# A change to a kernel

A Trainium2 kernel in raw Bass. Each change is traced through the code before it is run; then its result is given, and at the end why.

## The inputs

From the reference program:

~~~python
kernel_name = 'mk_vit_tower_postln_d2_tok_img512_r4_dff23c'
~~~

The reference program's inputs, by name, type and shape:

~~~text
x: float32 [64, 3, 224, 224]
L0_tok_W: float32 [128, 2352]
L0_tok_b: float32 [128]
L0_tok_class_token: float32 [1, 128]
L0_tok_pos_embed: float32 [65, 128]
L0_attn_w_qkv: float32 [384, 128]
L0_attn_b_qkv: float32 [384]
L0_attn_w_pre: float32 [8, 8]
L0_attn_w_post: float32 [8, 8]
L0_attn_w_out: float32 [128, 128]
L0_attn_b_out: float32 [128]
L0_ffn_gate_weight: float32 [128, 16]
L0_ffn_w1: float32 [16, 128, 128]
L0_ffn_b1: float32 [16, 128]
L0_ffn_w2: float32 [16, 128, 128]
L0_ffn_b2: float32 [16, 128]
L1_attn_W_qkv: float32 [128, 384]
L1_attn_b_qkv: float32 [384]
L1_attn_W_out: float32 [128, 128]
L1_attn_b_out: float32 [128]
L1_attn_omega: float32 [128]
L1_attn_p_coeff: float32 [128, 16]
L1_attn_q_coeff: float32 [128, 16]
L1_attn_gamma: float32 [128, 16]
L1_attn_adaptive_weights: float32 [2]
L1_ffn_gate_w: float32 [1, 128, 8]
L1_ffn_experts: float32 [8, 128, 128]
~~~

## The kernel

This version passes the check below. Parts that the changes do not touch are left out, as marked.

~~~python
from contextlib import ExitStack
from collections import namedtuple
import numpy as np
import concourse.bass as bass
from concourse import mybir
F32 = mybir.dt.float32
U32 = mybir.dt.uint32
ALU = mybir.AluOpType
ACT = mybir.ActivationFunctionType
AX = mybir.AxisListType
P = 128
IMAGES, TOKENS, DIM, HEADS = 64, 65, 128, 8
HEAD = DIM // HEADS
GI = 4
GROUPS = IMAGES // GI
GT = GI * TOKENS
# ... lines 17 to 23 left out
BLOCKS = PATCHES // QB
HALF = P // 2
QH = HALF // HEADS
SLOTS = GI * BLOCKS + 1
# ... lines 28 to 30 left out
PAIR = 2 * HEAD
PADDED = GI * HEADS * PAIR
# ... lines 33 to 39 left out
    at, out = 0, {}
# ... lines 41 to 74 left out
def wait_past(eng, sem, n):
    if not isinstance(n, int) or n > 0:
        eng.wait_ge(sem, n)
def wide(ap, shape):
    return ap.broadcast_to(shape)
def spread_queries(nc, pool, g, qp, qt, weights, S, qb=QB):
    by_image = qp[:, :].rearrange("p (b t) -> p b t", b=GI)
# ... lines 82 to 92 left out
def scores_of_group(nc, g, banks, qt, kt, S, between=None):
# ... lines 94 to 110 left out
def shift_scores(nc, dve, g, banks, e, mx, S, steps_mixed, causal=None):
# ... lines 112 to 126 left out
def normalise(nc, dve, g, e, total, inv, S):
# ... lines 128 to 131 left out
    dve.wait_ge(S.inverted, g + 1)
    nc.vector.tensor_tensor(e[:, :, :], e[:, :, :], wide(inv[:, :].unsqueeze(2), [P, SLOTS, TOKENS]),
                            ALU.mult).then_inc(S.probs_ready, 1)
def exp_of_group(nc, act, g, e, S):
    for u, (s0, s1) in enumerate(UNITS):
        act.wait_ge(S.shifted, 3 * g + u + 1)
        nc.scalar.activation(e[:, s0:s1, :], e[:, s0:s1, :], ACT.Exp,
                             scale=HEAD ** -0.5).then_inc(S.exp_done, 1)
def values_of_group(nc, pe, g, e, mix, mix_last, mixbanks, lastbank, at, v, obank, S, turned):
# ... lines 141 to 144 left out
    def image(b):
        if b >= 2:
            pe.wait_ge(S.at_ready, 5 * g + b)
        bank = mixbanks[b % 2]
# ... lines 149 to 160 left out
    pe.wait_ge(S.probs_ready, g + 1)
    turn(lastbank, e[:, SLOTS - 1, :], mix_last).then_inc(S.mixed, 1)
# ... lines 163 to 207 left out
def save_heads(nc, act, g, bank, ot, S):
    act.wait_ge(S.av_done, g + 1)
    wait_past(act, S.y_done, g)
    nc.scalar.activation(ot[:, :], bank[:, 0:GT], ACT.Copy).then_inc(S.ot_ready, 1)
def cleared_later(nc, prefix, names):
    return namedtuple("Signals", names)(*(nc.alloc_semaphore(name=prefix + n) for n in names.split()))
def named_semaphores(ctx, nc, prefix, names):
    return namedtuple("Signals", names)(*(ctx.enter_context(nc.semaphore(prefix + n)) for n in names.split()))
ATTN = ("scores_done max_done shifted exp_done summed inverted probs_ready mixed at_ready av_done "
        "ot_ready y_done z_ready centred squared ")
def embed_and_attend(nc, A, R):
    with ExitStack() as ctx:
        def sb(name, shape, dt=F32):
            return ctx.enter_context(nc.sbuf_tensor("a_" + name, shape, dt))
        banks = [ctx.enter_context(nc.psum_tensor(f"a_bank{i}", [P, 512], F32)) for i in range(8)]
        S = R.first_layer = cleared_later(nc, "a_", ATTN + "mean_done var_done sd_ready inverse h_done setup x0 x1 embedded ht_ready q_done k_done v_done rope_a "
                  "rope_ka rope_swapped kt_ready q_sum qt_ready v_ready tail_done tok_saved log_saved feat_saved ht_saved zeroed wmade v_cleared data_in step kernel_done "
                  "gate_peak gate_shifted gate_exp gate_total gate_inverse gate_probs gate_turned gate_copied best_found place_found routed")
# ... lines 226 to 231 left out
        vs = [sb(f"vs{i}", [P, PADDED]) for i in range(2)]
        e = [sb(f"e{i}", [P, SLOTS, TOKENS]) for i in range(2)]
        mx, total, inv = sb("mx", [P, SLOTS]), sb("total", [P, SLOTS]), sb("inv", [P, SLOTS])
        at = sb("at", [P, GI, HEADS, TOKENS])
        ot, z, zc, sq, sd, rs, hw = (sb(n, [P, GT]) for n in ("ot", "z", "zc", "sq", "sd", "rs", "hw"))
# ... lines 237 to 256 left out
        block = ctx.enter_context(nc.Block())
        @block.sync
        def _(sp):
            sp.dma_start(R.data[:, :], A["data"]).then_inc(S.data_in, 16)
            sp.dma_start(w[:, 0:KT * DIM], A["tok_w"]).then_inc(S.wmade, 16)
            sp.dma_start(w[0:KREST, KT * DIM:], A["tok_w_rest"]).then_inc(S.wmade, 16)
            def load(g, p):
                sp.dma_start(x[p][:, 0:KT * GP], A["x"][g]).then_inc(x_sem[p], 16)
                sp.dma_start(x[p][0:KREST, KT * GP:], A["x_rest"][g]).then_inc(x_sem[p], 16)
            load(0, 0)
            sp.dma_start(R.tables[:, :], A["tables"]).then_inc(S.setup, 16)
            load(1, 1)
            for i in steps(sp, 0, GROUPS // 2 - 1):
                for p in range(2):
                    sp.wait_ge(S.embedded, 2 * i + p + 1)
                    load(2 * i + p + 2, p)
            sp.wait_ge(S.kernel_done, 1)
            sp.dma_start(R.lag_rows, wide(kernel[:, :].unsqueeze(1), [P, TOKENS, 2 * TOKENS - 1])).then_inc(R.lags_saved, 16)
            sp.wait_ge(S.routed, 2 * EARLY)
            rows = lambda a: a.rearrange("(g p) k -> p g k", p=HALF)[:, 0:EARLY, :]
            sp.dma_start(rows(R.places), R.early_place[:, :, :]).then_inc(R.early_saved, 16)
            sp.dma_start(rows(R.gates), R.early_best[:, :, :]).then_inc(R.early_saved, 16)
            sp.wait_ge(R.lags_saved, 16)
            sp.wait_ge(R.early_saved, 32)
        @block.tensor
        def _(pe):
# ... lines 283 to 304 left out
            def mean(g, bank=4):
                pe.wait_ge(S.z_ready, g + 1)
                product(bank, T("mean"), z[:, :]).then_inc(S.mean_done, 1)
            def var(g, bank=5):
                pe.wait_ge(S.squared, g + 1)
                product(bank, T("mean"), sq[:, :]).then_inc(S.var_done, 1)
            def output(g, bank):
                pe.wait_ge(S.ot_ready, g + 1)
                product(bank, D("wo"), ot[:, :]).then_inc(S.y_done, 1)
            def mix_last_rows(g, bank):
                pe.wait_ge(S.probs_ready, g + 1)
                nc.tensor.matmul(bank, e[g % 2][:, SLOTS - 1, :], mix_last[:, :], start=True, stop=True).then_inc(S.mixed, 1)
# ... lines 317 to 332 left out
            for g, i, p in pipeline(pe, 3, GROUPS - 2, 4):
# ... lines 334 to 343 left out
                if exists(g - 1):
                    pe.wait_ge(S.ot_ready, g)
                    product(5, D("wo"), ot[:, :]).then_inc(S.y_done, 1)
# ... lines 347 to 358 left out
                if exists(g):
                    wait_past(pe, S.sd_ready, g)
                    if exists(g + 1):
                        pe.wait_ge(S.shifted, 3 * g + 6)
# ... lines 363 to 365 left out
                    pe.wait_ge(S.probs_ready, g + 1)
# ... lines 367 to 382 left out
                if exists(g):
                    pe.wait_ge(S.at_ready, 9 * g + 9)
                    values_of_image(nc, 2, at, vs[p], banks[7])
                    values_of_image(nc, 3, at, vs[p], banks[7]).then_inc(S.av_done, 1)
# ... lines 387 to 411 left out
            values_of_image(nc, 3, at, vs[0], banks[7]).then_inc(S.av_done, 1)
            var(n - 2, 0)
            pe.wait_ge(S.shifted, 3 * n + 3)
# ... lines 415 to 429 left out
            values_of_image(nc, 3, at, vs[1], banks[7]).then_inc(S.av_done, 1)
# ... lines 431 to 440 left out
        def _(dve):
            late_zc = cosine[:, 0, :]
            by_image = lambda bank: banks[bank][:, 0:GT].rearrange("p (b t) -> p b t", b=GI)
            def tokens(g, p):
                dve.wait_ge(S.embedded, g + 1)
                wait_past(dve, S.ht_saved, g - 1)
                nc.vector.scalar_tensor_tensor(
                    out=ht[p][:, :, 1:], in0=banks[0][:, 0:GP].rearrange("p (b t) -> p b t", b=GI),
                    scalar=D("tok_b"), in1=wide(D("pos")[:, 1:].unsqueeze(1), [P, GI, PATCHES]),
                    op0=ALU.add, op1=ALU.mult).then_inc(S.ht_ready, 1)
# ... lines 451 to 458 left out
            def rotate_keys(g):
# ... lines 460 to 466 left out
                nc.vector.tensor_tensor(kt[:, :], cosine[:, 1, :], swapped[:, 1, :], ALU.add).then_inc(S.kt_ready, 1)
            def values(g, p, bank=values_bank):
                dve.wait_ge(S.v_done, g + 1)
                wait_past(dve, S.av_done, g - 1)
                nc.vector.tensor_tensor(
                    padded_heads(vs[p][0:TOKENS]).rearrange("t (b c) h d -> t b c h d", b=GI),
                    bank[0:TOKENS, :].rearrange("t (b c h d) -> t b c h d", b=GI, h=2, d=HEAD),
                    wide(D("bv", TOKENS).rearrange("t (c h d) -> t c h d", h=2, d=HEAD).unsqueeze(1),
                         [TOKENS, GI, HEADS // 2, 2, HEAD]), ALU.add).then_inc(S.v_ready, 1)
            def residual(g, bank=5):
                dve.wait_ge(S.y_done, g + 1)
                nc.vector.scalar_tensor_tensor(out=z[:, :], in0=banks[bank][:, 0:GT], scalar=D("bo"),
                                               in1=R.h_feat[:, g, :], op0=ALU.add, op1=ALU.add).then_inc(S.z_ready, 1)
            def centre(g, bank=4, zc=zc):
                dve.wait_ge(S.z_ready, g + 1)
                dve.wait_ge(S.mean_done, g + 1)
                nc.vector.tensor_tensor(zc[:, :], z[:, :], banks[bank][:, 0:GT], ALU.subtract).then_inc(S.centred, 1)
# ... lines 484 to 501 left out
            def normalise_gates(g, p):
                dve.wait_ge(S.gate_exp, g + 1)
                nc.vector.tensor_reduce(gate_sums[:, 1, :], gates[p][:, :, :], AX.X, ALU.add).then_inc(S.gate_total, 1)
# ... lines 505 to 513 left out
            def find_places(g, bank=turned_gates):
                dve.wait_ge(S.gate_turned, g + 1)
                nc.vector.tensor_copy(aff[:, :], bank).then_inc(S.gate_copied, 1)
# ... lines 517 to 537 left out
            dve.wait_ge(S.v_cleared, 2)
# ... lines 539 to 585 left out
        def _(act):
            def square(g, zc=zc):
                act.wait_ge(S.centred, g + 1)
                nc.scalar.activation(sq[:, :], zc[:, :], ACT.Square).then_inc(S.squared, 1)
            def root(g, bank=5):
                act.wait_ge(S.var_done, g + 1)
                nc.scalar.activation(sd[:, :], banks[bank][:, 0:GT], ACT.Sqrt, bias=R.eps[:, :]).then_inc(S.sd_ready, 1)
# ... lines 593 to 601 left out
            act.wait_ge(S.v_cleared, 3)
# ... lines 603 to 644 left out
        def _(pool):
            def queries(g):
                pool.wait_ge(S.rope_a, g + 1)
                pool.wait_ge(S.rope_swapped, g + 1)
                nc.gpsimd.tensor_tensor(qp[:, :], cosine[:, 0, :], swapped[:, 0, :], ALU.add).then_inc(S.q_sum, 1)
# ... lines 650 to 659 left out
            nc.gpsimd.memset(R.h_tok[HALF:, :, :], 0.0).then_inc(S.zeroed, 1)
            pool.wait_ge(S.zeroed, 2)
            for i in range(2):
                nc.gpsimd.memset(vs[i][:, :], 0.0).then_inc(S.v_cleared, 1)
            pool.wait_ge(S.v_cleared, 2)
            nc.gpsimd.memset(at[HALF:, :, :, :], 0.0).then_inc(S.v_cleared, 1)
            pool.wait_ge(S.v_cleared, 3)
# ... lines 667 to 674 left out
def average_kernel(nc, dve, R, A, then, S):
# ... lines 676 to 689 left out
    nc.vector.tensor_reduce(kernel[:, PATCHES:], powers[:, :, :], AX.X, ALU.add).then_inc(S.kernel_done, 1)
# ... lines 691 to 700 left out
def route_and_gather(nc, A, R, xin, weights):
    with ExitStack() as ctx:
        def sb(name, shape, dt=F32):
            return ctx.enter_context(nc.sbuf_tensor("r_" + name, shape, dt))
# ... lines 705 to 708 left out
        banks = [ctx.enter_context(nc.psum_tensor(f"r_bank{i}", [P, 512], F32)) for i in range(8)]
        S = named_semaphores(R.ctx, nc, "r_", "step shifted exp_done probs turned best saved loaded loaded_rest loaded_last read "
# ... lines 711 to 726 left out
        block = ctx.enter_context(nc.Block())
        @block.vector
        def _(dve):
# ... lines 730 to 736 left out
            nc.vector.tensor_tensor(logits, logits, over(peak), ALU.subtract).then_inc(S.shifted, 1)
# ... lines 738 to 741 left out
            dve.wait_ge(S.exp_done, 1)
# ... lines 743 to 777 left out
        def _(act):
            act.wait_ge(S.shifted, 1)
            nc.scalar.activation(flat, flat, ACT.Exp).then_inc(S.exp_done, 1)
            act.wait_ge(S.adapt, 2)
            nc.scalar.activation(small[:, 3:5], small[:, 1:3], ACT.Exp).then_inc(S.adapt, 1)
            for g in range(GROUPS):
                act.wait_ge(S.gathered, g + 1)
                nc.scalar.activation(xin[:, g, :, :].rearrange("p e (b k) -> p e b k", b=GI),
                                     banks[4 + g % 4][:, :].rearrange("p (b e k) -> p e b k", b=GI, e=EXPERTS0),
                                     ACT.Copy).then_inc(S.stored, 1)
        @block.tensor
        def _(pe):
            pe.wait_ge(S.bv_spread, 1)
            nc.tensor.matmul(banks[3][:, 0:DIM], T("ones"), wo_bv[:, :], start=True, stop=True).then_inc(S.value_bias, 1)
            pe.wait_ge(S.probs, 1)
            for t in range(TILES):
                mm = nc.tensor.transpose(banks[0][:, t * TOKENS:(t + 1) * TOKENS],
                                         flat[:, t * P:(t + 1) * P], ident)
            mm.then_inc(S.turned, 1)
            for g in range(GROUPS):
                pe.wait_ge(S.picked, g + 1)
                wait_past(pe, S.stored, g - 3)
                for b in range(GI):
                    mm = nc.tensor.matmul(banks[4 + g % 4][:, b * P:(b + 1) * P], R.h_tok[:, g, b * DIM:(b + 1) * DIM],
                                          pick[g % 4][:, b * P:(b + 1) * P], start=True, stop=True)
                mm.then_inc(S.gathered, 1)
            pe.wait_ge(S.read, 32)
            for n in range(2):
                mm = nc.tensor.transpose(banks[2][:, n * IMAGES:(n + 1) * IMAGES], rows[:, n, :],
                                         T("ident", IMAGES)[:, 0:IMAGES])
            mm.then_inc(S.turned, 1)
        @block.gpsimd
        def _(pool):
            for i in range(4):
                nc.gpsimd.memset(pick[i][HALF:, :], 0.0).then_inc(S.padded, 1)
        @block.sync
        def _(sp):
            flat_places = R.places.rearrange("(g n) k -> g (n k)", g=GROUPS)
            def load(n):
                first, end = PIECES[n]
                sp.dma_start(place_all[:, first:end, :], wide(flat_places[first:end].unsqueeze(0),
                                                              [TOKENS, end - first, GI * P])).then_inc(loads[n], 16)
            load(0)
            load(1)
            sp.dma_start(weights[:, 0, :, :], A["w1"].rearrange("d (e f) -> d e f", e=EXPERTS0)).then_inc(R.weights_in, 16)
            sp.dma_start(weights[:, 1, :, :], A["w2"].rearrange("d (e f) -> d e f", e=EXPERTS0)).then_inc(R.weights_in, 16)
            sp.wait_ge(S.best, TILES + 1)
            late_rows = lambda a: a[EARLY * GI * EXPERTS0:, :].rearrange("(t p) k -> p t k", p=P)
            sp.dma_start(late_rows(R.places), placef[:, :, :]).then_inc(S.saved, 16)
            sp.wait_ge(S.saved, 16)
            load(2)
            sp.dma_start(late_rows(R.gates), best[:, :, :]).then_inc(S.saved, 16)
            sp.wait_ge(S.saved, 32)
            sp.dma_start(rows[:, 0, :], R.places.rearrange("(b n) k -> b (n k)", b=IMAGES)).then_inc(S.read, 16)
            sp.dma_start(rows[:, 1, :], R.gates.rearrange("(b n) k -> b (n k)", b=IMAGES)).then_inc(S.read, 16)
            sp.wait_ge(S.read, 32)
            sp.wait_ge(S.loaded, 16)
            sp.wait_ge(S.loaded_rest, 16)
            sp.wait_ge(S.loaded_last, 16)
def run_experts(nc, A, R, xin, yout, weights, put):
    with ExitStack() as ctx:
        def sb(name, shape, dt=F32):
            return ctx.enter_context(nc.sbuf_tensor("f_" + name, shape, dt))
        N = GROUPS * GI * TOP
        banks = [ctx.enter_context(nc.psum_tensor(f"f_bank{i}", [P, 512], F32)) for i in range(8)]
        S = named_semaphores(R.ctx, nc, "f_", "first hidden second out_done equal")
# ... lines 844 to 849 left out
        block = ctx.enter_context(nc.Block())
        @block.tensor
        def _(pe):
            def first(e):
                wait_past(pe, S.hidden, e - 3)
                nc.tensor.matmul(banks[e % 4][:, :], weights[:, 0, e, :], xin[:, :, e, :], start=True,
                                 stop=True).then_inc(S.first, 1)
            def second(e):
                pe.wait_ge(S.hidden, e + 1)
                wait_past(pe, S.out_done, e - 3)
                nc.tensor.matmul(banks[4 + e % 4][:, :], weights[:, 1, e, :], hidden[e % 4][:, :], start=True,
                                 stop=True).then_inc(S.second, 1)
            pe.wait_ge(R.weights_in, 32)
            first(0)
            first(1)
            for e in range(EXPERTS0):
                if e + 2 < EXPERTS0:
                    first(e + 2)
                second(e)
        @block.scalar
        def _(act):
            for e in range(EXPERTS0):
                act.wait_ge(S.first, e + 1)
                wait_past(act, S.second, e - 3)
                nc.scalar.activation(hidden[e % 4][:, :], banks[e % 4][:, :], ACT.Gelu_apprx_tanh,
                                     bias=D("b1")[:, e:e + 1]).then_inc(S.hidden, 1)
        @block.vector
        def _(dve):
            def placing(g):
                nc.vector.tensor_tensor(put(g, g + 2), wide(iota, [P, 2, GI, TOKENS]), of_slots(R.place_of, g),
                                        ALU.is_equal).then_inc(S.equal, 1)
            for e in range(EARLY):
                placing(2 * e)
            for e in range(EXPERTS0):
                dve.wait_ge(S.second, e + 1)
                nc.vector.tensor_scalar(yout[:, :, :, e * TOP:(e + 1) * TOP],
                                        banks[4 + e % 4][:, :].rearrange("p (g b k) -> p g b k", g=GROUPS, b=GI),
                                        D("b2")[:, e:e + 1], None, ALU.add).then_inc(S.out_done, 1)
                if EARLY <= e < EXPERTS0 // 2:
                    placing(2 * e)
        @block.gpsimd
        def _(pool):
            for e in range(0, EXPERTS0, 2):
                pool.wait_ge(S.equal, e // 2 + 1)
                nc.gpsimd.tensor_tensor(put(e, e + 2), put(e, e + 2), of_slots(R.gate_of, e), ALU.mult)
def by_channel(R):
    return R.h_tok[:, :, :].rearrange("t g n -> t (g n)").rearrange("t (d i) -> t d i", i=IMAGES)
def scatter_and_norm(nc, A, R, yout, put, lags):
    with ExitStack() as ctx:
        def sb(name, shape, dt=F32):
            return ctx.enter_context(nc.sbuf_tensor("s_" + name, shape, dt))
        banks = [ctx.enter_context(nc.psum_tensor(f"s_bank{i}", [P, 512], F32)) for i in range(6)]
        S = named_semaphores(R.ctx, nc, "s_", "turned rows_ready scattered summed centred "
                  "squared var_ready sd_ready inverse h_done tail_done feat_saved")
        rows = [sb(f"yrows{i}", [P, GI * DIM]) for i in range(2)]
        sq = [sb(f"sq{i}", [TOKENS, GI, DIM]) for i in range(2)]
        zc = [sb(f"zc{i}", [TOKENS, GI, DIM]) for i in range(3)]
        total, var, sd, rs = ([sb(f"{n}{i}", [TOKENS, GI]) for i in range(3)]
                                          for n in ("total", "var", "sd", "rs"))
        T = lambda name, rows=P: R.tables[0:rows, TABLES[name][0]:TABLES[name][0] + TABLES[name][1]]
        tok = lambda n: by_channel(R)[0:TOKENS, :, GI * n:GI * (n + 1)].rearrange("t d b -> t b d")
        inside = lambda n: 0 <= n < GROUPS
        block = ctx.enter_context(nc.Block())
        @block.sync
        def _(sp):
            L = 2 * TOKENS - 1
            whole = R.lag_rows.rearrange("e s l -> e (s l)")
            view = whole[:, PATCHES:PATCHES + TOKENS * (L - 1)].rearrange("e (s t) -> s e t", t=L - 1)
            sp.dma_start(lags[0:TOKENS, :, :], view[:, :, 0:TOKENS]).then_inc(R.lags_in, 16)
            sp.dma_start(lags[TOKENS:, :, :], view[0:P - TOKENS, :, 0:TOKENS]).then_inc(R.lags_in, 16)
        @block.tensor
        def _(pe):
            def turn(n):
                wait_past(pe, S.rows_ready, n - 1)
                for b in range(GI):
                    mm = nc.tensor.transpose(banks[n % 2][:, b * DIM:(b + 1) * DIM], yout[:, n, b, :], T("ident"))
                mm.then_inc(S.turned, 1)
            def scatter(n):
                pe.wait_ge(S.rows_ready, n + 1)
                wait_past(pe, S.centred, n - 1)
                for b in range(GI):
                    here = banks[2 + n % 2][0:TOKENS, b * DIM:(b + 1) * DIM]
# ... lines 932 to 951 left out
        def _(dve):
            def centre(n):
                summed = banks[2 + n % 2][0:TOKENS, :].rearrange("t (b d) -> t b d", b=GI)
                dve.wait_ge(S.scattered, n + 1)
                nc.vector.tensor_reduce(total[n % 3][:, :], summed, AX.X, ALU.add).then_inc(S.summed, 1)
                dve.wait_ge(S.summed, n + 1)
                wait_past(dve, S.squared, n - 2)
                wait_past(dve, S.h_done, n - 2)
                nc.vector.scalar_tensor_tensor(out=zc[n % 3][:, :, :], in0=wide(total[n % 3][:, :].unsqueeze(2), [TOKENS, GI, DIM]),
                                               scalar=-1.0 / DIM, in1=summed, op0=ALU.mult, op1=ALU.add).then_inc(S.centred, 1)
# ... lines 962 to 965 left out
            def spread(n):
                dve.wait_ge(S.squared, n + 1)
                wait_past(dve, S.sd_ready, n - 2)
                nc.vector.tensor_reduce(var[n % 3][:, :], sq[n % 2][:, :, :], AX.X, ALU.add).then_inc(S.var_ready, 1)
            def save_features(n):
                dve.wait_ge(S.tail_done, n + 1)
                nc.vector.tensor_copy(R.h_feat[:, n, :], banks[4 + n % 2][:, 0:GT]).then_inc(S.feat_saved, 1)
# ... lines 973 to 982 left out
        def _(act):
# ... lines 984 to 992 left out
            def square(n):
                act.wait_ge(S.centred, n + 1)
                wait_past(act, S.var_ready, n - 1)
                nc.scalar.activation(sq[n % 2][:, :, :], zc[n % 3][:, :, :], ACT.Square).then_inc(S.squared, 1)
            def normalise(n):
                act.wait_ge(S.inverse, n + 1)
                for b in range(GI):
                    ins = nc.scalar.activation(tok(n)[:, b, :], zc[n % 3][:, b, :], ACT.Copy, scale=rs[n % 3][:, b:b + 1])
# ... lines 1001 to 1010 left out
        @block.gpsimd
        def _(pool):
            def based(n):
                pool.wait_ge(S.h_done, n + 1)
                nc.gpsimd.tensor_tensor(R.base[0:TOKENS, n, :].rearrange("t (b d) -> t b d", b=GI), tok(n),
                                        wide(R.bias1[0:TOKENS, :].unsqueeze(1), [TOKENS, GI, DIM]),
# ... lines 1017 to 1060 stand in the diff
        h = [sb(f"h1_{i}", [P, GT]) for i in range(2)]
# ... lines 1062 to 1073 stand in the diff
        T = lambda name, rows=P: R.tables[0:rows, TABLES[name][0]:TABLES[name][0] + TABLES[name][1]]
        turnbanks, ybank, obank = banks[0:2], banks[2], banks[3]
# ... lines 1076 to 1081 stand in the diff
        block = ctx.enter_context(nc.Block())
        @block.tensor
        def _(pe):
            def scores(g):
# ... lines 1086 to 1089 left out
                wait_past(pe, S.shifted, 3 * g)
                for b in range(GI):
                    cols = slice(b * TOKENS, (b + 1) * TOKENS)
                    for p in range(2):
                        for r in range(STRIPS):
                            rows = slice(32 * r, 32 * r + 32)
                            nc.tensor.matmul(sc[HALF * p:HALF * (p + 1), r, cols], qm[rows, p, b * TOKENS:b * TOKENS + PATCHES],
# ... lines 1097 to 1100 left out
                mm.then_inc(S.scores_done, 1)
            def queries_keys(g):
                nc.tensor.matmul(sc[:, 0, 0:GT], D("wq1"), R.h_feat[:, g, :], start=True, stop=True).then_inc(S.q_done, 1)
                nc.tensor.matmul(sc[:, 1, 0:GT], D("wk1"), R.h_feat[:, g, :], start=True, stop=True).then_inc(S.k_done, 1)
# ... lines 1105 to 1119 left out
            def turn_pair(g, p, n):
                for r in range(STRIPS):
                    for b in range(2):
                        for q in range(2):
                            rows = slice(HALF * q, HALF * (q + 1))
                            o = turnbanks[q][0:TOKENS, (b * STRIPS + r) * HALF:(b * STRIPS + r + 1) * HALF]
# ... lines 1126 to 1136 left out
                mm.then_inc(S.z_turned, 1)
            def gates(g):
                pe.wait_ge(S.zf_ready, g + 1)
                for b in range(GI):
# ... lines 1141 to 1151 stand in the diff
                    pe.wait_ge(S.probs_ready, 2 * g + 1)
                    wait_past(pe, S.at_ready, 5 * g)
                    turn_pair(g, p, 0)
                    wait_past(pe, S.ot_ready, g)
                    turn_last(g, p)
                if exists(g - 2):
                    gates(g - 2)
                if exists(g + 2):
# ... lines 1160 to 1168 stand in the diff
                    turn_pair(g, p, 1)
                    pe.wait_ge(S.at_ready, 5 * g + 3)
                    pe.wait_ge(S.v_ready, g + 1)
                    values_of_image(nc, 0, at, vs[p], obank)
                    values_of_image(nc, 1, at, vs[p], obank)
                if exists(g - 1):
                    output(g - 1)
                if exists(g):
                    pe.wait_ge(S.at_ready, 5 * g + 5)
                    values_of_image(nc, 2, at, vs[p], obank)
                    values_of_image(nc, 3, at, vs[p], obank).then_inc(S.av_done, 1)
        @block.vector
        def _(dve):
            def mask(g, n, e):
                raw = sc[:, :, 2 * n * TOKENS:(2 * n + 2) * TOKENS].rearrange("p r (b j) -> p r b j", b=2)
                nc.vector.tensor_tensor(e[:, units[n], :].rearrange("p (r b) j -> p r b j", b=2), raw,
                                        wide(T("causal").unsqueeze(1).unsqueeze(1), [P, STRIPS, 2, TOKENS]),
                                        ALU.mult).then_inc(S.masked, 1)
            def peaks(g, n, e):
                dve.wait_ge(S.masked, 2 * g + n + 1)
                nc.vector.tensor_reduce(mx[:, units[n]], e[:, units[n], :], AX.X, ALU.max).then_inc(S.max_done, 1)
            def shift(g, n, e):
                part = e[:, units[n], :]
                dve.wait_ge(S.max_done, 3 * g + 2 * n + 1)
                nc.vector.tensor_tensor(part, part, wide(mx[:, units[n]].unsqueeze(2), [P, UNIT, TOKENS]),
                                        ALU.subtract).then_inc(S.shifted, 1)
            def peak_of_last(g):
                nc.vector.tensor_reduce(mx[:, LAST:LAST + 1], last_scores, AX.X, ALU.max).then_inc(S.max_done, 1)
            def shift_last(g, e):
                dve.wait_ge(S.max_done, 3 * g + 2)
                nc.vector.tensor_scalar(e[:, LAST, :], last_scores, mx[:, LAST:LAST + 1], None, ALU.subtract).then_inc(S.shifted, 1)
            def invert(g, n, e):
                dve.wait_ge(S.exp_done, 2 * g + n + 1)
                wait_past(dve, S.probs_ready, 2 * g - 1 + n)
                nc.vector.tensor_reduce(total[:, parts[n]], e[:, parts[n], :], AX.X, ALU.add).then_inc(S.summed, 1)
                dve.wait_ge(S.summed, 2 * g + n + 1)
                nc.vector.reciprocal(inv[:, parts[n]], total[:, parts[n]]).then_inc(S.inverted, 1)
            def residual(g):
# ... lines 1207 to 1209 left out
                nc.vector.scalar_tensor_tensor(out=z[:, :, :].rearrange("t b d -> t (b d)"), in0=ybank[0:TOKENS, :],
                                               scalar=R.blend[0:TOKENS, 0:1], in1=R.base[0:TOKENS, g, :],
                                               op0=ALU.mult, op1=ALU.add).then_inc(S.z_ready, 1)
            def total_of_rows(g):
                dve.wait_ge(S.z_ready, g + 1)
                wait_past(dve, S.mean_scaled, g)
                nc.vector.tensor_reduce(sums[:, :], z[:, :, :], AX.X, ALU.add).then_inc(S.sum_done, 1)
# ... lines 1217 to 1222 stand in the diff
                    wait_past(dve, S.turned, 3 * g)
                    mask(g + 1, 0, e[1 - p])
                    mask(g + 1, 1, e[1 - p])
                    peaks(g + 1, 0, e[1 - p])
                    peak_of_last(g + 1)
                    shift(g + 1, 0, e[1 - p])
# ... lines 1229 to 1240 stand in the diff
                act.wait_ge(S.shifted, 3 * g + n + 2)
                nc.scalar.activation(e[:, parts[n], :], e[:, parts[n], :], ACT.Exp, scale=HEAD ** -0.5).then_inc(S.exp_done, 1)
            def queries_keys(g):
                act.wait_ge(S.q_done, g + 1)
                wait_past(act, S.scores_done, g)
                wait_past(act, S.last_ready, g)
                for p in range(2):
                    nc.scalar.activation(qm[:, p, :], sc[:, 0, 0:GT], ACT.Identity, bias=parity_bias[:, p:p + 1],
                                         scale=T("parity")[:, p:p + 1]).then_inc(S.q_ready, 1)
                act.wait_ge(S.k_done, g + 1)
                nc.scalar.activation(kt[:, :], sc[:, 1, 0:GT], ACT.Identity, bias=D("bk1")).then_inc(S.kt_ready, 1)
            def save_pair(g, n):
                act.wait_ge(S.turned, 3 * g + 2 * n + 1)
                wait_past(act, S.av_done, g)
                for q in range(2):
                    own = at[0:TOKENS, 2 * n:2 * n + 2, q:HEADS:2, 0:PATCHES]
                    nc.scalar.activation(own, turnbanks[q][0:TOKENS, :].rearrange("t (b r i) -> t b r i", b=2, r=STRIPS),
                                         ACT.Copy).then_inc(S.at_ready, 1)
            def save_last(g):
                act.wait_ge(S.turned, 3 * g + 2)
                nc.scalar.activation(at[0:TOKENS, :, :, PATCHES], lastbank.rearrange("t (b r h) -> t b r h", b=GI, h=HEADS)[:, :, 0, :],
                                     ACT.Copy).then_inc(S.at_ready, 1)
            def save_values(g, p):
                act.wait_ge(S.v_done, g + 1)
                wait_past(act, S.av_done, g - 1)
                nc.scalar.activation(padded_heads(vs[p][0:TOKENS]), sc[0:TOKENS, 2, :].rearrange("t (n h d) -> t n h d", h=2, d=HEAD),
                                     ACT.Copy).then_inc(S.v_ready, 1)
            def average(g):
                act.wait_ge(S.sum_done, g + 1)
                wait_past(act, S.centred, g)
                nc.scalar.activation(means[:, :], sums[:, :], ACT.Copy, scale=1.0 / DIM).then_inc(S.mean_scaled, 1)
            def save_rows(g):
                act.wait_ge(S.z_turned, g + 1)
                wait_past(act, S.gates_done, g)
                nc.scalar.activation(zf[:, :], ybank[:, 0:GT], ACT.Copy, scale=SMALL).then_inc(S.zf_ready, 1)
            def squares(g):
                act.wait_ge(S.centred, g + 1)
                wait_past(act, S.squared, GI * g)
                for b in range(GI):
                    nc.scalar.activation(sq[:, b, :], base[:, g, b, :], ACT.Square, scale=SMALL,
                                         accum_out=R.var[:, bass.ds(GI * g + b, 1)]).then_inc(S.squared, 1)
# ... lines 1282 to 1288 stand in the diff
                    save_rows(g - 2)
                if exists(g):
                    save_pair(g, 0)
                    save_last(g)
# ... lines 1293 to 1295 left out
                    queries_keys(g + 2)
                if exists(g + 1):
                    exponent(g + 1, 0, e[1 - p])
                if exists(g):
# ... lines 1300 to 1305 stand in the diff
                if exists(g):
                    save_heads(nc, act, g, obank, ot, S)
                if exists(g - 2):
                    squares(g - 2)
        @block.gpsimd
        def _(pool):
# ... lines 1312 to 1314 left out
            def last_queries(g):
                pool.wait_ge(S.q_ready, 2 * (g + 1))
                wait_past(pool, S.scores_done, g)
# ... lines 1318 to 1322 left out
            def normalise(g, n, e):
                part, size = parts[n], UNIT + 1 - n
                pool.wait_ge(S.inverted, 2 * g + n + 1)
                nc.gpsimd.tensor_tensor(e[:, part, :], e[:, part, :], wide(inv[:, part].unsqueeze(2), [P, size, TOKENS]),
                                        ALU.mult).then_inc(S.probs_ready, 1)
            def centre(g):
# ... lines 1329 to 1339 stand in the diff
                if exists(g + 1):
                    normalise(g + 1, 0, e[1 - p])
                if exists(g - 1):
                    centre(g - 1)
                if exists(g + 1):
# ... lines 1345 to 1350 stand in the diff
            return ctx.enter_context(nc.sbuf_tensor("e_" + name, shape, dt))
        ITERS = 8
        E = EXPERTS1
        SL = E * TOP
        LISTS = P // E
        banks = [ctx.enter_context(nc.psum_tensor(f"e_bank{i}", [P, 512], F32)) for i in range(6)]
        S = named_semaphores(R.ctx, nc, "e_", "step col_sum col_done turned listed listing lists chosen everyone index "
                  "got turned2 x_ready y_done y_ready turned3 gated mixed squared root scattered weights "
                              "prepared roots scales root_turned root_rows root_saved plain stored0 stored1 rescaled")
        var, fin, rstd, rstd2, sd = (sb(n, [TOKENS, IMAGES]) for n in ("var", "fin", "rstd", "rstd2", "sd"))
        eps, sd_rows = sb("eps_small", [TOKENS, 1]), sb("sd_rows", [IMAGES, TOKENS])
        plain = [sb(f"plain{i}", [TOKENS, GI, DIM]) for i in range(2)]
        base = R.base[0:TOKENS, :, :].rearrange("t g (b d) -> t g b d", b=GI)
# ... lines 1364 to 1366 left out
        colsum, rowsum, cinv, rinv = sb("colsum", [TOKENS, E]), sb("rowsum", [TOKENS, IMAGES]), sb("cinv", [TOKENS, E]), sb("rinv", [TOKENS, IMAGES])
        final = sb("final", [TOKENS, GI, LISTS, E])
        cand = sb("cand", [P, GT])
# ... lines 1370 to 1373 left out
        at, hit = sb("at_slot", [SL, 1]), sb("hit", [SL, P])
        mine = sb("mine", [SL, 2])
        alone = sb("alone", [SL, SL])
        same, before = sb("same", [SL, SL]), sb("before", [SL, SL])
# ... lines 1378 to 1382 left out
        z, sq, res = sb("z_rows", [SL, DIM]), sb("sq_rows", [SL, DIM]), sb("res", [SL, DIM])
# ... lines 1384 to 1386 left out
        block = ctx.enter_context(nc.Block())
        @block.vector
        def _(dve):
# ... lines 1390 to 1415 left out
            for it in range(ITERS):
                nc.vector.tensor_reduce(colsum[:, :], gates.rearrange("t b e -> t e b"), AX.X, ALU.add).then_inc(S.col_sum, 1)
# ... lines 1418 to 1484 left out
        def _(pe):
            pe.wait_ge(S.roots, 2)
            nc.tensor.transpose(banks[5][0:IMAGES, 0:TOKENS], sd[:, :], T("ident", TOKENS)[:, 0:TOKENS]).then_inc(S.root_turned, 1)
# ... lines 1488 to 1517 left out
        def _(act):
            act.wait_ge(S.prepared, 2)
            nc.scalar.activation(sd[:, :], var[:, :], ACT.Sqrt, bias=eps[:, :]).then_inc(S.roots, 1)
            act.wait_ge(S.prepared, 3)
            nc.scalar.activation(sd[:, :], var[:, :], ACT.Sqrt, bias=R.eps[0:TOKENS, :]).then_inc(S.roots, 1)
            act.wait_ge(S.root_turned, 1)
            nc.scalar.activation(sd_rows[:, :], banks[5][0:IMAGES, 0:TOKENS], ACT.Copy).then_inc(S.root_rows, 1)
            act.wait_ge(S.scales, 1)
            for i in steps(act, 0, GROUPS // 2):
                for p in range(2):
                    g = 2 * i + p
                    wait_past(act, stored[p], 16 * i)
                    for b in range(GI):
                        nc.scalar.activation(plain[p][:, b, :], base[:, g, b, :], ACT.Copy,
                                             scale=rstd2[:, bass.ds(GI * g + b, 1)]).then_inc(S.plain, 1)
            act.wait_ge(S.squared, 1)
            nc.scalar.activation(s1[:, 4:5], s1[:, 3:4], ACT.Sqrt, bias=R.eps[0:SL, :]).then_inc(S.root, 1)
        @block.sync
        def _(sp):
            sp.dma_start(experts[:, :], A["experts"]).then_inc(S.weights, 16)
            sp.wait_ge(S.root_rows, 1)
            sp.dma_start(R.roots.rearrange("(b t) n -> b (t n)", b=IMAGES), sd_rows[:, :]).then_inc(S.root_saved, 16)
            for i in steps(sp, 0, GROUPS // 2):
                for p in range(2):
                    sp.wait_ge(S.plain, GI * (2 * i + p + 1))
                    sp.dma_start(outs[2 * i + p], plain[p][:, :, :]).then_inc(stored[p], 16)
        @block.gpsimd
        def _(pool):
            for p in range(2):
                pool.wait_ge(stored[p], 16 * (GROUPS // 2))
            pool.wait_ge(S.root_saved, 16)
            pool.wait_ge(S.index, 1)
            rows = out.rearrange("b t d -> (b t) d")
            nc.gpsimd.indirect_dma_start(sd_x[:, :], None, R.roots, bass.IndirectOffsetOnAxis(ap=take[:, :], axis=0)).then_inc(S.got, 16)
            nc.gpsimd.indirect_dma_start(norm[:, :], None, rows, bass.IndirectOffsetOnAxis(ap=take[:, :], axis=0)).then_inc(S.got, 16)
            pool.wait_ge(S.index, 2)
            nc.gpsimd.indirect_dma_start(out.rearrange("b t d -> (b t) d"),
                                         bass.IndirectOffsetOnAxis(ap=put[:, :], axis=0), res[:, :], None,
                                         bounds_check=TOTAL - 1, oob_is_err=False).then_inc(S.scattered, 16)
            pool.wait_ge(S.scattered, 16)
def vision_tower(nc, A, out):
    with ExitStack() as ctx:
        def sb(name, shape, dt=F32, where=ctx):
            return where.enter_context(nc.sbuf_tensor(name, shape, dt))
        def scratch(name, shape):
            return nc.dram_tensor(name, shape, F32, kind="Internal").ap()
        class R:
# ... lines 1565 to 1570 left out
            early_saved = ctx.enter_context(nc.semaphore("early_saved"))
            blend, bias1 = sb("blend", [P, 2]), sb("bias1", [P, DIM])
            place_of, gate_of = sb("place_of", [P, IMAGES]), sb("gate_of", [P, IMAGES])
            var = sb("var", [TOKENS, IMAGES])
# ... lines 1575 to 1577 left out
            places = scratch("places", (IMAGES * EXPERTS0, TOP))
            gates = scratch("gates", (IMAGES * EXPERTS0, TOP))
            lags_saved = ctx.enter_context(nc.semaphore("lags_saved"))
            weights_in = ctx.enter_context(nc.semaphore("weights_in"))
            lags_in = ctx.enter_context(nc.semaphore("lags_in"))
        R.ctx = ctx
        embed_and_attend(nc, A, R)
        R.base = sb("base", [P, GROUPS, GI * DIM])
        put = lambda g, end: R.base[:, g:end, 0:GT].rearrange("p g (b t) -> p g b t", b=GI)
        yout_home = ctx.enter_context(ExitStack())
        yout = sb("yout", [P, GROUPS, GI, EXPERTS0 * TOP], F32, yout_home)
        with ExitStack() as inner:
            xin = sb("xin", [P, GROUPS, EXPERTS0, GI * TOP], F32, inner)
            weights = sb("expert_weights", [P, 2, EXPERTS0, DIM], F32, inner)
            route_and_gather(nc, A, R, xin, weights)
            run_experts(nc, A, R, xin, yout, weights, put)
# ... lines 1594 to 1602 stand in the diff
    inv = (f(1.0) / f(10000.0) ** (np.arange(0, HEAD, 4, dtype=f) / f(HEAD))).astype(f)
    n = np.arange(TOKENS)
    local, chunk = (n % 64).astype(f), (n // 64).astype(f)
    cos, sin = np.zeros((HEAD, TOKENS), f), np.zeros((HEAD, TOKENS), f)
# ... lines 1607 to 1609 left out
    return np.tile(cos, (HEADS, 1)), np.tile(sin, (HEADS, 1))
def tables():
# ... lines 1612 to 1620 left out
    put("same_query", r[:, None] % QH == r[None, :HALF] % QH)
    rows = np.arange(GI * HEADS)
    put("same_image", (r[:, None] // 32 == rows[None, :] // HEADS) & (r[:, None] % 32 < HEADS))
    put("head_mask", r[:, None] // HEAD == np.arange(4 * HEADS)[None, :] % HEADS)
# ... lines 1625 to 1635 left out
def lay_out(a):
# ... lines 1637 to 1666 left out
    c1, c2, c3 = np.split(a["L1_attn_b_qkv"], 3)
# ... lines 1668 to 1696 left out
~~~

## The check

Each version is built for the chip and then run in the instruction-level simulator with its race detector on. The run must end, and the outputs must be finite and agree with the reference within bounds. A version can fail by a data race, a semaphore race, a deadlock, NaN or inf, wrong values, a read of memory that it has not written, or a refusal by the build. The simulator fills memory that was never written with NaN and refuses most reads of bytes that still belong to an earlier tile.

## Change 1, to the kernel above

~~~diff
--- before.py
+++ after.py
@@ -1017,44 +1017,24 @@
                                         ALU.add)
             for n in range(GROUPS):
                 based(n)
-def moving_average(nc, A, R, lags):
-    with ExitStack() as ctx:
-        CH = 512 // IMAGES
-        CHUNKS = DIM // CH
-        banks = [ctx.enter_context(nc.psum_tensor(f"c_bank{i}", [P, 512], F32)) for i in range(4)]
-        S = named_semaphores(R.ctx, nc, "c_", "done added")
-        nc.clear_and_free_semaphores(list(R.first_layer))
-        tok = by_channel(R)
-        base = R.base[0:TOKENS, :, :].rearrange("t g (b d) -> t (g b) d", b=GI)
-        block = ctx.enter_context(nc.Block())
-        @block.tensor
-        def _(pe):
-            pe.wait_ge(R.lags_in, 32)
-            for c in range(CHUNKS):
-                bank = banks[c % 4][0:TOKENS, :].rearrange("t (b e) -> t b e", e=CH)
-                wait_past(pe, S.added, c - 3)
-                for j in range(CH):
-                    mm = nc.tensor.matmul(bank[:, :, j], lags[:, c * CH + j, :], tok[:, c * CH + j, :], start=True, stop=True)
-                mm.then_inc(S.done, 1)
-        @block.vector
-        def _(dve):
-            for c in range(CHUNKS):
-                dve.wait_ge(S.done, c + 1)
-                here = base[:, :, c * CH:(c + 1) * CH]
-                nc.vector.scalar_tensor_tensor(
-                    out=here, in0=banks[c % 4][0:TOKENS, :].rearrange("t (b e) -> t b e", e=CH),
-                    scalar=R.blend[0:TOKENS, 1:2], in1=here, op0=ALU.mult, op1=ALU.add).then_inc(S.added, 1)
-def attend_causally(nc, A, R):
+def attend_causally(nc, A, R, lags, spare):
     with ExitStack() as ctx:
         def sb(name, shape, dt=F32):
             return ctx.enter_context(nc.sbuf_tensor("b_" + name, shape, dt))
+        CH = 512 // IMAGES
+        CHUNKS = DIM // CH
+        home = [0]
+        def reuse(n):
+            home[0] += n
+            return spare[:, home[0] - n:home[0]]
         STRIPS, PAIRS = P // 32, GI // 2
         UNIT = STRIPS * 2
         LAST = UNIT
         FIRST = (0, UNIT + 1)
         sc = ctx.enter_context(nc.psum_tensor("b_scores", [P, STRIPS, 512], F32))
         banks = [ctx.enter_context(nc.psum_tensor(f"b_bank{i}", [P, 512], F32)) for i in range(4)]
-        S = named_semaphores(R.ctx, nc, "b_", "scores_done masked max_done shifted exp_done summed inverted probs_ready "
+        nc.clear_and_free_semaphores(list(R.first_layer))
+        S = named_semaphores(R.ctx, nc, "b_", "averaged added scores_done masked max_done shifted exp_done summed inverted probs_ready "
                              "turned at_ready av_done ot_ready y_done z_ready sum_done mean_scaled centred squared "
                              "h_copied q_done q_ready k_done kt_ready last_ready v_done v_ready v_cleared biased "
                              "gate_mean gate_ready z_turned zf_ready gates_done gates_saved")
@@ -1062,12 +1042,12 @@
         qm, kt = sb("qm", [P, 2, GT]), sb("kt", [P, GT])
         qlast = sb("qlast", [P, GI, 32])
         parity_bias = sb("parity_bias", [P, 2])
-        vs = [sb(f"vs{i}", [P, PADDED]) for i in range(2)]
-        e = [sb(f"e{i}", [P, SLOTS, TOKENS]) for i in range(2)]
+        vs = [reuse(PADDED) for i in range(2)]
+        e = [reuse(SLOTS * TOKENS).rearrange("p (s t) -> p s t", s=SLOTS) for i in range(2)]
         mx, total, inv = sb("mx", [P, SLOTS]), sb("total", [P, SLOTS]), sb("inv", [P, SLOTS])
-        at = sb("at", [P, GI, HEADS, TOKENS])
-        ot = sb("ot", [P, GT])
-        z, sq = sb("z", [TOKENS, GI, DIM]), sb("sq", [TOKENS, GI, DIM])
+        at = reuse(GI * HEADS * TOKENS).rearrange("p (b h t) -> p b h t", b=GI, h=HEADS)
+        ot = reuse(GT)
+        z, sq = (reuse(GI * DIM)[0:TOKENS].rearrange("t (b d) -> t b d", b=GI) for i in range(2))
         sums, means = sb("sums", [TOKENS, GI]), sb("means", [TOKENS, GI])
         zf, gate = sb("zf", [P, GT]), sb("gate", [P, EXPERTS1])
         D = lambda name, rows=P: R.data[0:rows, DATA[name][0]:DATA[name][0] + DATA[name][1]]
@@ -1076,6 +1056,8 @@
         lastbank = banks[3][0:TOKENS, 384:512]
         last_scores = sc[:, STRIPS - 1, GT:GT + TOKENS]
         base = R.base[0:TOKENS, :, :].rearrange("t g (b d) -> t g b d", b=GI)
+        by_image = R.base[0:TOKENS, :, :].rearrange("t g (b d) -> t (g b) d", b=GI)
+        tok = by_channel(R)
         gatebank = ybank[0:TOKENS, GT:GT + GI * EXPERTS1]
         units = [slice(s, s + UNIT) for s in FIRST]
         parts = [slice(0, UNIT + 1), slice(UNIT + 1, SLOTS)]
@@ -1141,11 +1123,19 @@
                     mm = nc.tensor.matmul(gatebank[:, b * EXPERTS1:(b + 1) * EXPERTS1], zf[:, b * TOKENS:(b + 1) * TOKENS],
                                           gate[:, :], start=True, stop=True)
                 mm.then_inc(S.gates_done, 1)
+            def average(c0, c1):
+                for c in range(c0, c1):
+                    bank = banks[c % 4][0:TOKENS, :].rearrange("t (b e) -> t b e", e=CH)
+                    wait_past(pe, S.added, c - 3)
+                    for j in range(CH):
+                        mm = nc.tensor.matmul(bank[:, :, j], lags[:, c * CH + j, :], tok[:, c * CH + j, :], start=True, stop=True)
+                    mm.then_inc(S.averaged, 1)
             nc.tensor.matmul(banks[2][:, 0:EXPERTS1], T("mean"), D("gate1"), start=True, stop=True).then_inc(S.gate_mean, 1)
-            pe.wait_ge(S.gate_ready, 1)
             for g, i, p in pipeline(pe, 2, GROUPS + 2):
                 if exists(g + 1):
                     scores(g + 1)
+                if isinstance(g, int) and g == -1:
+                    average(3, 6)
                 if exists(g - 2):
                     turn_rows(g - 2)
                 if exists(g):
@@ -1160,9 +1150,17 @@
                     if exists(g + 1):
                         pe.wait_ge(S.masked, 2 * (g + 2))
                     queries_keys(g + 2)
+                if isinstance(g, int) and g == -2:
+                    pe.wait_ge(R.lags_in, 32)
+                    average(0, 2)
+                    pe.wait_ge(S.gate_ready, 1)
+                    average(2, 3)
                 if exists(g + 1):
                     pe.wait_ge(S.masked, 2 * (g + 2))
                     values(g + 1, 1 - p)
+                if isinstance(g, int) and g == -1:
+                    average(6, CHUNKS)
+                    pe.wait_ge(S.added, CHUNKS)
                 if exists(g):
                     pe.wait_ge(S.probs_ready, 2 * g + 2)
                     pe.wait_ge(S.at_ready, 5 * g + 2)
@@ -1217,6 +1215,14 @@
             nc.vector.tensor_scalar(parity_bias[:, :], T("parity"), D("bq1"), None, ALU.mult).then_inc(S.biased, 1)
             dve.wait_ge(S.gate_mean, 1)
             nc.vector.tensor_tensor(gate[:, :], D("gate1"), banks[2][:, 0:EXPERTS1], ALU.subtract).then_inc(S.gate_ready, 1)
+            def add_average(c0, c1):
+                for c in range(c0, c1):
+                    dve.wait_ge(S.averaged, c + 1)
+                    here = by_image[:, :, c * CH:(c + 1) * CH]
+                    nc.vector.scalar_tensor_tensor(
+                        out=here, in0=banks[c % 4][0:TOKENS, :].rearrange("t (b e) -> t b e", e=CH),
+                        scalar=R.blend[0:TOKENS, 1:2], in1=here, op0=ALU.mult, op1=ALU.add).then_inc(S.added, 1)
+            add_average(0, 3)
             for g, i, p in pipeline(dve, 1, GROUPS + 1):
                 if exists(g + 1):
                     dve.wait_ge(S.scores_done, g + 2)
@@ -1229,12 +1235,17 @@
                     shift_last(g + 1, e[1 - p])
                     peaks(g + 1, 1, e[1 - p])
                     shift(g + 1, 1, e[1 - p])
+                    if isinstance(g, int) and g == -1:
+                        add_average(3, 8)
                     invert(g + 1, 0, e[1 - p])
                 if exists(g - 1):
                     residual(g - 1)
                     total_of_rows(g - 1)
                 if exists(g + 1):
                     invert(g + 1, 1, e[1 - p])
+                if isinstance(g, int) and g == -1:
+                    add_average(8, CHUNKS)
+                    dve.wait_ge(S.added, CHUNKS)
         @block.scalar
         def _(act):
             def exponent(g, n, e):
@@ -1282,7 +1293,6 @@
             def save_gates(g):
                 act.wait_ge(S.gates_done, g + 1)
                 nc.scalar.activation(R.gates1[:, g, :], gatebank, ACT.Copy).then_inc(S.gates_saved, 1)
-            act.wait_ge(S.v_cleared, 3)
             act.wait_ge(S.biased, 1)
             for g, i, p in pipeline(act, 2, GROUPS + 2):
                 if exists(g - 2):
@@ -1300,6 +1310,8 @@
                     save_pair(g, 1)
                 if exists(g + 1):
                     exponent(g + 1, 1, e[1 - p])
+                    if isinstance(g, int) and g == -1:
+                        act.wait_ge(S.v_cleared, 3)
                     save_values(g + 1, 1 - p)
                 if exists(g - 1):
                     average(g - 1)
@@ -1329,11 +1341,11 @@
                 pool.wait_ge(S.mean_scaled, g + 1)
                 nc.gpsimd.tensor_tensor(base[:, g, :, :], z[:, :, :], wide(means[:, :].unsqueeze(2), [TOKENS, GI, DIM]),
                                         ALU.subtract).then_inc(S.centred, 1)
-            for i in range(2):
-                nc.gpsimd.memset(vs[i][:, :], 0.0).then_inc(S.v_cleared, 1)
-            pool.wait_ge(S.v_cleared, 2)
-            nc.gpsimd.memset(at[HALF:, :, :, :], 0.0).then_inc(S.v_cleared, 1)
-            pool.wait_ge(S.v_cleared, 3)
+            def clear():
+                for i in range(2):
+                    nc.gpsimd.memset(vs[i][:, :], 0.0).then_inc(S.v_cleared, 1)
+                pool.wait_ge(S.v_cleared, 2)
+                nc.gpsimd.memset(at[HALF:, :, :, :], 0.0).then_inc(S.v_cleared, 1)
             for g, i, p in pipeline(pool, 2, GROUPS + 1):
                 if exists(g + 2):
                     last_queries(g + 2)
@@ -1345,6 +1357,8 @@
                     normalise(g + 1, 1, e[1 - p])
                 if exists(g + 2):
                     copy(g + 2, p)
+                if isinstance(g, int) and g == -2:
+                    clear()
 def norm_and_route(nc, A, R, out):
     with ExitStack() as ctx:
         def sb(name, shape, dt=F32):
@@ -1594,9 +1608,8 @@
         with ExitStack() as inner:
             lags = sb("lags", [P, DIM, TOKENS], F32, inner)
             scatter_and_norm(nc, A, R, yout, put, lags)
-            moving_average(nc, A, R, lags)
+            attend_causally(nc, A, R, lags, yout[:, :, :, :].rearrange("p g b s -> p (g b s)"))
         yout_home.close()
-        attend_causally(nc, A, R)
         norm_and_route(nc, A, R, out)
 def rope_tables():
     f = np.float32
~~~

### Trace

1. Hunks, in order.
 - `moving_average` goes, with its `c_` semaphores, four banks, Block and `wait_ge(R.lags_in, 32)`.
 - `attend_causally` gains `lags, spare`, `reuse`, the moved `clear_and_free_semaphores`, and signals `averaged`, `added`.
 - `vs`, `e`, `at`, `ot`, `z`, `sq` become slices of `yout`.
 - `by_image` and `tok` views are added.
 - PE gains `average` at g = -2 and -1 on `banks[0..3]`, and the `gate_ready` wait moves.
 - DVE gains `add_average`: (0,3), (3,8), (8,16).
 - ACT's `v_cleared` wait moves to g = -1.
 - Pool's memsets move into `clear()` at g = -2, and its last wait goes.
 - The call now sits inside `inner`, before `yout_home.close()`.

2. Does `spare` hold the slices? The 512-column matmul against `xin[:, :, e, :]` gives 16·4·TOP = 512, so TOP = 8. `pick` with 128 columns per image gives EXPERTS0 = 16. `yout` is 16·4·128 = 8192 words. `PADDED` is 4·8·32 = 1024. `FIRST = (0, 9)` with UNIT 8 gives SLOTS = 17. The sum is 2·1024 + 2·17·65 + 4·8·65 + 260 + 2·512 = 2048 + 2210 + 2080 + 260 + 1024 = 7622 words, below 8192. The slices are disjoint.

3. Is the total SBUF larger than a passing phase? With `yout` and `lags` live, `scatter_and_norm` also held `yrows` 4096 B, `sq` 4096 B and `zc` 6144 B. The attention's own tiles are now `qm` 2080, `kt` 1040, `qlast` 512, `zf` 1040, `h` 2080 and small ones, about 7 KiB. That is below scatter's 14 KiB. PSUM is 4 + 4 banks. Both fit.

4. Who writes the reused bytes before they are read? `vs` is memset whole. `at[HALF:]` is memset, and `save_pair` and `save_last` fill rows 0..64. `e` is filled by `mask` (both units) and `shift_last` (slot 8). `ot` and `z` are written before their signals. `yout`'s last reader is `turn` in the previous Block, whose results feed that Block's later work. These reads find new data.

5. Can a memset land after `save_values(0)`? Pool runs two memsets, waits `v_cleared` 2, then runs the third. ACT waits for 3 at g = -1 before `save_values(0)`, and `save_pair(0)` comes one trip later. PE reads `vs` after `v_ready` and `at` after `at_ready`. The removed Pool wait guarded nothing later on Pool that touches `at`. This closes.

6. PE banks. CH = 512 // 64 = 8 and CHUNKS = 16. At g = -2, chunks 0 and 1 use banks 0 and 1. `gate_ready` is waited before chunk 2 takes bank 2, which DVE read for `gate`. Chunk 3 takes bank 3 with no wait, its first use here. Chunk 4 waits `added >= 1`, when DVE has finished chunk 0; chunk 15 waits 12, and chunk 11 was its bank's last user. Scores use the separate `sc` banks. `turn_pair(0)` follows `wait_ge(S.added, 16)`. No two engines share a bank here.

7. Can the interleaving deadlock? DVE adds 0..2 before the scores. PE issues `scores(0)`, then chunks 3 to 5, needing at most `added` 2. `queries_keys(1)` and `values(0)` need `masked` 2, which DVE supplies from `scores_done`. Chunk 6 needs 3. Chunk 7 needs 4, given by `add_average(3, 8)` after the shifts. Chunk 11 needs 8, still inside that call. Chunk 12 needs 9, which comes after `invert(0,0)` and `invert(0,1)`. Those need `exp_done` 1 and 2 from ACT; ACT first needs `q_done` and `k_done` 2, issued by PE before chunk 6. DVE then finishes 16 and PE's final wait passes. The bodies of `pipeline`, `copy` and part of `values` are left out; the printed guards fit starts at -2 and -1. No cycle is found.

8. Operands and moved reads. `lags` is waited on (32) before chunk 0, and `tok` was written in the previous Block. Each add has one PSUM tensor and one SBUF tensor on VectorE. `residual(0)` reads `base` after DVE's wait for `added` 16; Pool's `centre(0)` follows through `z_ready`, `sum_done` and `mean_scaled`. Values and order hold.

9. The semaphore clear. The passing text read `S = named_semaphores(R.ctx, nc, "c_", "done added")`, then `nc.clear_and_free_semaphores(list(R.first_layer))`, then a Block. The signals used in that Block were taken before the numbers were released, so none could be a cleared one. The `b_` signals came only after a whole Block. Now the clear and release come first, `b_` is allocated next, and `b_`'s Block follows. Can a `b_` signal be a just-cleared hardware semaphore? The released set is some sixty names, and `b_` takes over thirty. Freeing exists so that the numbers can be used again.

10. If a number is reused, does anything order the clear before its first use? The engines have separate instruction streams and meet only through semaphores, as the Trainium skill's architecture page says. Between the clear and the Block stand only semaphore and tile allocations, views and `Block()`. PE's first instruction increments `S.gate_mean` with no wait, and DVE starts with `biased`. If another engine issues the clear, it can fall after either increment and erase it, or leave an old count visible to a wait such as `wait_ge(S.gate_mean, 1)`. The removed Block was the separation. Which number the allocator returns, and whether the clear carries a barrier, are not in the printed lines; the order of lines is.

11. Weighing. Space, banks, data order and wait counts close. The open place is the clear moved directly ahead of the allocation and first use of `b_`, met at the first instructions of the block. The forecast is a semaphore race there, with a pass still possible if the numbers are not reused or the clear synchronises.

Verdict before the run: it fails with a semaphore race (chance of passing: 45 in 100).

### Result

The version failed with a semaphore race.

~~~text
SemaphoreRace: Activation (I-5949) waits for semaphore $133 b_biased >= 1 but is not ordered after Pool (I-4267) (cleared it to 0), which can make it false again: on hardware the wait may pass before that, after it, or never.
~~~

## Trying a fix

Steps 9 and 10 found it: Activation's I-5949 waits for $133, `b_biased` >= 1, unordered after Pool's clear I-4267. The clear needs a whole Block before `b_`; with `moving_average` gone, `scatter_and_norm`'s Block can supply it, after the `s_` names are taken.

~~~diff
--- before.py
+++ after.py
@@ -902,4 +902,5 @@
         S = named_semaphores(R.ctx, nc, "s_", "turned rows_ready scattered summed centred "
                   "squared var_ready sd_ready inverse h_done tail_done feat_saved")
+        nc.clear_and_free_semaphores(list(R.first_layer))
         rows = [sb(f"yrows{i}", [P, GI * DIM]) for i in range(2)]
         sq = [sb(f"sq{i}", [TOKENS, GI, DIM]) for i in range(2)]
@@ -1034,5 +1035,4 @@
         sc = ctx.enter_context(nc.psum_tensor("b_scores", [P, STRIPS, 512], F32))
         banks = [ctx.enter_context(nc.psum_tensor(f"b_bank{i}", [P, 512], F32)) for i in range(4)]
-        nc.clear_and_free_semaphores(list(R.first_layer))
         S = named_semaphores(R.ctx, nc, "b_", "averaged added scores_done masked max_done shifted exp_done summed inverted probs_ready "
                              "turned at_ready av_done ot_ready y_done z_ready sum_done mean_scaled centred squared "
~~~

The `s_` signals are taken before the release, so none is a cleared number, and the scatter Block separates the clear from `b_`, as the `c_` Block did. First-layer signals have no printed use after their own Block, though a left-out one would break. Fewer numbers are live than when `b_` is taken before the release. A later race hidden by the early stop is the other risk; the printed waits for banks and reused tiles close. Chance of passing: 82 in 100.

The patched version failed with a data race.

~~~text
RaceCondition: Serialization hazard (Pool instruction with Q7 core 0 writing SBUF partitions 64-79 then Pool instruction with Q7 core 4 writing SBUF partitions 64-79): the earlier instruction is Pool instruction #171 and engine Pool is only synchronized with Pool instructions through #170 when the current instruction issues; two Q7 cores both reading, or both writing, the same 16 SBUF partitions at the same time can corrupt data and hang the Pool engine (seen on trn2 hardware). Make the Pool engine wait for the earlier instruction's completion before it issues the current one.
Earlier instruction:
I-6429 :  PL Memset wait:S[b_v_cleared]>=2 out=[dt.float32@yout_set+528546:[[8192, 64], [1, 2080]]] mode=Const constant=0  update:S[b_v_cleared]++1
Current instruction:
[cut]
~~~

### A second try, on top of the first

The semaphore race is gone and a fault it hid now shows, one that step 5 wrongly cleared. Pool #171 is I-6429, the memset of `at[HALF:, :, :, :]` in `clear()`: it starts at partition 64, so Q7 core 0 writes partitions 64-79. The current instruction's text is cut, but the message says core 4 writes the same partitions, as in an operand starting at partition 0. Pool is synchronized only through #170, likely the second `vs` memset, counted by the wait for 2. The change dropped `pool.wait_ge(S.v_cleared, 3)`, so the next trip's Pool work follows unguarded. The hazard concerns cores on one partition range, not readers of `at`. Pool must wait for the third increment before its next instruction; the end of `clear()` covers whatever comes next.

~~~diff
--- before.py
+++ after.py
@@ -1347,4 +1347,5 @@
                 pool.wait_ge(S.v_cleared, 2)
                 nc.gpsimd.memset(at[HALF:, :, :, :], 0.0).then_inc(S.v_cleared, 1)
+                pool.wait_ge(S.v_cleared, 3)
             for g, i, p in pipeline(pool, 2, GROUPS + 1):
                 if exists(g + 2):
~~~

With the wait, #171 is complete before any later Pool instruction issues, and the existing wait for 2 still covers the earlier side. The count reaches 3 from Pool's own three memsets, so no deadlock is added, and ACT's wait for 3 keeps its meaning. No space is used. What remains is a further race in the interleaved averaging that this stop hid; the printed bank and `added` waits close there. Chance of passing: 86 in 100.

The patched version passed the check.

The runs confirm both edits: the moved clear ended the semaphore race, the restored wait the Pool hazard; the patched version was not run on a chip. It cures both and gives up only the removal of Pool's last wait. "The clear needs a whole Block" and "before its next instruction" ask too much: an order after the clear, and a wait before the current instruction, suffice. The first try's "the printed waits for banks and reused tiles close" is false for the third memset, on the reused tile `at`: nothing made Pool wait for it. The second try rests on a message whose current instruction is cut, so which later Pool instruction meets the memset is not known.

## Why change 1 failed

A wait and a clear of the same semaphore must be ordered. The "b_" waits use a number already cleared for reuse, so here they must come after the clear, as the message says. Before the change the "c_" names were allocated ahead of the clear, and a whole Block stood between it and "b_". The Trainium skill says that engines run separate streams and meet only through semaphores, so by the code a chip could lose the count and hang, or pass early on a stale one (not run).

The second fault has its own rule: two Q7 cores must not both read, or both write, the same 16 partitions at one time. The cores are counted from the operand's start partition, and the Trainium skill's GPSIMD page says that consecutive Pool instructions are not a barrier between cores. Before the change, Pool's wait for the third memset protected these lines. By the message a chip can corrupt data or hang the Pool engine.

The trace in hindsight. The forecast of a semaphore race was right. Steps 9 and 10 decided it: clear first, "b_" allocated from the freed numbers, no ordering before first use. Step 10 left open which number is reused and whether the clear synchronises; the first message settles both for `b_biased`.

Step 5 missed the second fault. It asked which later Pool work touches `at`, while the hazard lies in the partitions that two cores serve, whatever the tile. Its "This closes" does not hold, and the first race hid that. Step 11 repeats the error where it lets data order close and names the clear as the one open place.

Step 7's deadlock check rested on the left-out `pipeline` and `copy`; the patched version keeps the same interleaving and passes, so that doubt closes for the simulator.

To carry over. When a change deletes or moves a block around a semaphore clear-and-free, check whether names allocated afterwards can take the freed numbers, and what orders each engine's first wait or increment on them after the clear. When it drops a Pool wait, compare the start partitions of the Pool operands on either side, even where they touch different tiles.
